# A change to a kernel

A Trainium2 kernel in raw Bass. Each change is traced through the code before it is run; then its result is given, and at the end why.

## The inputs

From the reference program:

~~~python
kernel_name = 'mk_gnn_resnorm_d2_gnn_r8_1ce8ad'
~~~

The reference program's inputs, by name, type and shape:

~~~text
x: float32 [6250, 128]
src: int32 [100000]
dst: int32 [100000]
edge_attr_64: float32 [100000, 64]
edge_weight: float32 [100000]
L0_gnn_We1: float32 [64, 128]
L0_gnn_be1: float32 [128]
L0_gnn_We2: float32 [128, 128]
L0_gnn_be2: float32 [128]
L0_gnn_Wt: float32 [1, 128]
L0_gnn_bt: float32 [128]
L0_gnn_Wn1: float32 [256, 128]
L0_gnn_bn1: float32 [128]
L0_gnn_Wn2: float32 [128, 128]
L0_gnn_bn2: float32 [128]
L1_gnn_W_rel0: float32 [128, 128]
L1_gnn_b_rel0: float32 [128]
L1_gnn_W_root0: float32 [128, 128]
L1_gnn_W_rel1: float32 [128, 128]
L1_gnn_b_rel1: float32 [128]
L1_gnn_W_root1: float32 [128, 128]
~~~

## The kernel

This version passes the check below. Parts that the changes do not touch are left out, as marked.

~~~python
import concourse.bass as bass
from concourse import mybir
from contextlib import ExitStack
def gnn_program(nc, x, src, dst, edge_attr, edge_time, We1, be1, We2, be2, Wt, bt, Wn1, bn1, Wn2, bn2,
                Wr0, br0, Wo0, Wr1, br1, Wo1, out):
    f32, bf16, f16, i32 = mybir.dt.float32, mybir.dt.bfloat16, mybir.dt.float16, mybir.dt.int32
    ALU, ACT, AX = mybir.AluOpType, mybir.ActivationFunctionType, mybir.AxisListType
    P = 128
    N, F = x.shape
    E, CH = edge_attr.shape
    NT = -(-N // P)
    NP = NT * P
    WN = P
    NWIN = NP // WN
    TPG = 4
    GE = TPG * P
    NG = -(-E // GE)
    LAST = E - GE
    REPEATED = NG * GE - E
    U = 4
    assert NG % U == 0 and F == P
    HALVES = 2
    CT = 7
    NCH = NT // CT
    CN = CT * P
    BR = 3
    NODE_ROUND = NG // U - 2 - (NCH - 2) * BR
    LAG = 5
    LAST_DUE = NG - 3
    assert 2 * CH == P and NCH * CT == NT and NCH == 7 and NODE_ROUND > 2 * NCH + 1
    TAIL = N - (NT - 1) * P
# ... lines 32 to 38 stand in the diff
    NS = NG - ND
# ... lines 40 to 50 stand in the diff
    WIDTH = [sum(W[b] for b in blocks) for blocks in PASS_BLOCKS]
    ADDED = [sum(len(blocks) for blocks in PASS_BLOCKS[:p]) for p in range(PASSES + 1)]
# ... lines 53 to 63 stand in the diff
        def sb(name, shape, dt=f32):
            return ctx.enter_context(nc.sbuf_tensor(name, shape, dt))
        def bank(name):
            return ctx.enter_context(nc.psum_tensor(name, [P, 512], f32))
        def sem(name):
            return ctx.enter_context(nc.semaphore(name))
# ... lines 70 to 78 left out
        iota = sb("iota", [P, WN])
# ... lines 80 to 84 left out
        GC = HALVES * P * TPG
        dst_abs, dst_rel, src_idx = sb("dst_abs", [P, GC]), sb("dst_rel", [P, GC]), sb("src_idx", [P, GC], i32)
        base_row = sb("base_row", [1, HALVES * P], i32)
        blk_row = sb("blk_row", [1, NB + 1], i32)
        blk_base = sb("blk_base", [P, NB + 1])
        flag = sb("flag", [1, 1], i32)
        lo, hi, base, over = (sb(n, [P, HALVES]) for n in ("lo", "hi", "base", "over"))
        over1, over_f = sb("over1", [P, 1]), sb("over_f", [1, 1])
        over2, over_f2, span_hi, span_lo, most = sb("over2", [P, 1]), sb("over_f2", [1, 1]), sb("span_hi", [P, NB]), sb("span_lo", [P, 1]), sb("most", [P, 1])
        short_of = sb("short_of", [P, NB])
        past_due = sb("past_due", [P, HALVES, NCH])
        due, late = sb("due", [P, HALVES]), sb("late", [P, HALVES])
        idx = sb("idx", [P, U, TPG], i32)
        rows = sb("rows", [P, U, TPG, F])
        onehot2 = sb("onehot", [P, 2, TPG, WN])
        later = dst_abs[:, :].rearrange("p (v j n) -> p v j n", v=2, j=TPG)
        onehot = [onehot2[:, 0, :, :], onehot2[:, 1, :, :], later[:, 0, :, :], later[:, 1, :, :]]
        rel_w = sb("rel_w", [P, TPG])
        fm = sb("fm", [P, 2, CN])
        nm, done_rows = sb("nm", [P, 2, CT, F]), sb("done_rows", [P, 2, CT, F])
# ... lines 105 to 111 stand in the diff
            size = 4 if dt in (f32, i32) else 2
            for d in shape[1:]:
                size *= d
            assert offset % 32 == 0 and offset + size <= ARENA, (name, offset, size)
            return nc.alloc_sbuf_tensor_at(name, shape, dt, offset=arena_at + offset)
# ... lines 117 to 127 stand in the diff
        OD = shared("OD", [P, 2, 5, AW], f16, V + 22016)
        abuf = shared("abuf", [P, 2, 5, AW], bf16, V + 31840)
        own = shared("own", [P, NT, F], f32, V)
        xs = shared("xs", [P, 2, CT, F], f32, V + 25088)
        OH = shared("OH", [P, 2, NT, 16], f16, V)
        SV = shared("SV", [P, 2, 2, NT, 16], f16, V + 3136)
        prod = shared("prod", [P, NT, TPG], f32, V + 9408)
        rank32 = shared("rank32", [P, TPG], f32, V + 10208)
        rank = shared("rank", [P, TPG], f16, V + 10240)
        OHs = shared("OHs", [P, 2, TPG, NT], f16, V + 10272)
# ... lines 138 to 167 stand in the diff
        diag = shared("diag", [P, HALVES, P], f32, V + 12640)
        eq2 = shared("eq2", [P, LC // TPG, 2], f16, V + 13664)
        eq3 = shared("eq3", [P, LC // TPG, 1], f16, V + 14176)
        B = [bank(f"bank{i}") for i in range(8)]
        ps_t, ps_h, ps_e, ps_z, ps_s, ps_u = B[:6]
        ps_d = ps_s[:, WN:2 * WN]
        ps_run, ps_perm = ps_u[:, 0:NT], ps_u[:, 64:64 + 2 * NT].rearrange("p (a t) -> p a t", a=2)
        tile_banks = (B[1], B[2], B[3], B[5], B[0])
        count_banks = (B[4], B[5], B[6], B[1])
        def pair(i):
# ... lines 178 to 189 left out
        def as_rows(bank_ap, t):
            return bank_ap[:, 0:width(t)].rearrange("p (t f) -> p t f", f=F)
        s = {n: sem(n) for n in (
            "weights", "src_in", "dst_in", "src_cast", "src_turned", "src_ready", "dst_turned", "bounds", "edge_pads", "first_weights", "consts", "ident_zero", "zeroed", "prep", "masked", "lists_ready",
# ... lines 194 to 202 left out
        oh_out = [sem(f"oh_out{u}") for u in range(U)]
        oh_in = [sem(f"oh_in{u}") for u in range(U)]
# ... lines 205 to 231 left out
        def over_steps(eng, step, lags):
            for k in range(2 * U):
                step(k, k % U, k)
            with eng.Fori(2, NG // U) as i:
                for u in range(U):
                    step(i * U + u, u, i)
            for k in range(NG, NG + lags):
                step(k, k % U, k)
        def has(k, lag):
            return not isinstance(k, int) or 0 <= k - lag < NG
# ... lines 242 to 247 left out
        def first_of(ph, general):
            return 0 if general or ph == 0 else ND
        def done_before(ph, general):
            return ph * NG if general or ph == 0 else NG + (ph - 1) * NS
        def message_steps(eng, step, hook, done, lags, last_steps):
            for k in range(FIRST_SB):
                step(k, k % U, k, ("first", k, None))
            def superblock(sb_, c):
                for h in range(SBL):
                    step(FIRST_SB + SBL * sb_ + h, h % U, FIRST_SB // U + BR * sb_ + h // U, (sb_, h, c))
# ... lines 258 to 262 left out
            with eng.Fori(1, NSB - (NCH - 2) - 1) as r:
                superblock(r, None)
            superblock(NSB - (NCH - 2) - 1, None)
            with eng.Fori(0, NCH - 2) as c:
                superblock(c + (NSB - (NCH - 2)), c)
            for h in range(2 * U):
                k = NG - 2 * U + h
                step(k, k % U, k, (NSB, h, NCH - 2))
                hook(NCH - 2, h)
            for k in range(NG, NG + lags):
                step(k, k % U, k, None)
                if k < NG + SBL - 2 * U:
                    hook(NCH - 2, 2 * U + k - NG)
                last_steps(k)
        def units_of(l):
            if l >= IN_SLOTS:
                return range(0)
# ... lines 280 to 286 stand in the diff
        def last_of(n):
            return 1 if n == 0 else 0
        def until_stored(eng, n):
            return lambda c: eng.wait_ge(stored[n + 1][0], 16 * (c + 1))
        block = ctx.enter_context(nc.Block())
        @block.sync
        def _(sp):
# ... lines 294 to 296 left out
            def load_rows(semaphore, frm, c, u):
# ... lines 298 to 301 left out
                else:
                    sp.dma_start(xs[:, u, :, :],
                                 frm[bass.ds(c * CN, CN), :].rearrange("(t p) f -> p t f", p=P)).then_inc(semaphore, 32)
            def store_rows(m, to, c, u):
# ... lines 306 to 309 left out
                else:
                    sp.dma_start(to[bass.ds(c * CN, CN), :].rearrange("(t p) f -> p t f", p=P),
# ... lines 312 to 321 left out
            full = (NG - 1 - P) // 64 * 64
            for to, frm, got in ((src_i, src, "src_in"), (dst_i, dst, "dst_in")):
                one(to[:, 0, :], frm[0:P * GE].rearrange("(q e) -> q e", e=GE), s[got])
                one(to[0:full, 1, :], frm[P * GE:(P + full) * GE].rearrange("(q e) -> q e", e=GE), s[got])
                one(to[full:NG - 1 - P, 1, :], frm[(P + full) * GE:(NG - 1) * GE].rearrange("(q e) -> q e", e=GE), s[got])
                one(to[NG - 1 - P:NG - P, 1, :], frm[LAST:E].rearrange("(q e) -> q e", e=GE), s[got])
# ... lines 328 to 330 left out
            sp.dma_start(x_rows[0:TAIL, NT - 1, :], x[N - TAIL:N, :]).then_inc(x_in[NCH - 1], 16)
            weights = [(w[:, :], d) for w, d in ((we1[0:CH, 0, :], We1), (we1[CH:2 * CH, 1, :], We1), (we2, We2), (wn2, Wn2),
# ... lines 333 to 342 left out
            def edges(g, u, i):
                wait(sp, s["t_done"], g - U + 1)
                first = LAST if isinstance(g, int) and g == NG - 1 else g * GE
                sp.dma_start(ea[:, u, :, :], edge_attr[bass.ds(first, GE), :].rearrange("(p j) c -> p j c", j=TPG)).then_inc(ea_in[u], 16)
                wait_alone(sp, s["sig_done"], g - U + 1)
                sp.dma_start(tsb[:, u, :], edge_time[bass.ds(first, GE)].rearrange("(a e) -> a e", a=1).to_broadcast((P, GE))).then_inc(ts_in[u], 16)
# ... lines 349 to 368 left out
                    wait(sp, node[2]["added"], c - 1)
                    sp.dma_start(xr[:, c % 2, :, :], table[1][rows_of, :].rearrange("(t p) f -> p t f", p=P)).then_inc(residual_in[c % 2], 16)
            def store(n, c, u):
                rows_written(sp, n, c)
# ... lines 373 to 386 stand in the diff
                whole = b - (t == 1 and n == 2)
                first = (NCH - 1) * CN
                sp.dma_start(to[first + a * P:first + whole * P, :].rearrange("(t p) f -> p t f", p=P),
                             done_rows[:, last_of(n), a:whole, :]).then_inc(stored[n + 1][last_of(n)], 16)
                if whole < b:
                    sp.dma_start(to[N - TAIL:N, :], done_rows[0:TAIL, last_of(n), CT - 1, :]).then_inc(stored[n + 1][last_of(n)], 16)
            def any_order():
                with sp.Fori(1, NG // U - 1) as i:
                    for u in range(U):
                        edges(i * U + u, u, i)
                for g in range(NG - U, NG):
# ... lines 398 to 405 left out
            def sorted_order():
                def superblock(b, c):
                    for h in range(SBL):
                        if h == SBL - 1 and c is not None:
                            store(0, c, 0)
                        if c is not None:
                            keep_onehot(FIRST_SB + SBL * b + (h - 2 * U), h % U)
                        edges(FIRST_SB + SBL * b + h, h % U, FIRST_SB // U + BR * b + h // U)
                for k in range(U, FIRST_SB):
                    edges(k, k % U, k // U)
                superblock(0, None)
                with sp.Fori(1, NSB - (NCH - 2)) as b:
                    superblock(b, None)
                with sp.Fori(0, NCH - 2) as c:
                    superblock(c + (NSB - (NCH - 2)), c)
                for h in range(2 * U):
                    g = NG - 2 * U + h
                    keep_onehot(g - 2 * U, g % U)
                    edges(g, g % U, g // U)
                for g in range(NG - 2 * U, NG):
                    keep_onehot(g, g % U)
                    if g == NG - 2 * U + 5:
# ... lines 428 to 435 left out
                for ph in (1, 2):
                    late = 2 * (ph == 2)
                    for l in range(NS):
                        if l >= U:
                            load_onehot(ph, l)
                        if l in (HOOKS - 8, HOOKS - 4):
                            load_chunk(ph, (l - (HOOKS - 8)) // 4)
                        c = chunk_at(l, U)
                        if c is not None and c + 2 < NCH:
                            load_chunk(ph, c + 2)
                        c = chunk_at(l, U + 2 + late)
# ... lines 447 to 455 stand in the diff
                            load_onehot(2, l)
                    for t in BOTH:
                        store_last(ph, t)
                    sp.wait_ge(stored[ph + 1][0], 16 * (NCH // 2 + 2 + (ph == 2)))
# ... lines 460 to 467 left out
        @block.gpsimd
        def _(pool):
            nc.gpsimd.memset(dst_i[:, 1, :], N).then_inc(s["edge_pads"], 1)
            nc.gpsimd.memset(src_i[:, 1, :], 0).then_inc(s["edge_pads"], 1)
            nc.gpsimd.memset(x_rows[:, NT - 1, :], 0.0).then_inc(s["edge_pads"], 1)
# ... lines 473 to 480 left out
            nc.gpsimd.iota(iota[:, :], pattern=[[1, WN]], base=0, channel_multiplier=0,
                           allow_small_or_imprecise_dtypes=True).then_inc(s["consts"], 1)
            nc.gpsimd.iota(win_base[:, :], pattern=[[WN, NWIN]], base=0, channel_multiplier=0,
                           allow_small_or_imprecise_dtypes=True).then_inc(s["consts"], 1)
            nc.gpsimd.iota(past_due[:, :, NCH - 1], pattern=[[P, HALVES]], base=1 - LAST_DUE, channel_multiplier=1,
                           allow_small_or_imprecise_dtypes=True).then_inc(s["consts"], 1)
            nc.gpsimd.iota(past_due[:, :, 0:NCH - 1], pattern=[[P, HALVES], [-BR * U, NCH - 1]], base=1 + LAG - NODE_ROUND * U, channel_multiplier=1,
                           allow_small_or_imprecise_dtypes=True).then_inc(s["consts"], 1)
            nc.gpsimd.memset(eps_c[:, :], EPS).then_inc(s["consts"], 1)
            nc.gpsimd.iota(short_of[:, :], pattern=[[W[0] - W[1], NB]], base=WN - W[0], channel_multiplier=0,
                           allow_small_or_imprecise_dtypes=True).then_inc(s["consts"], 1)
            nc.gpsimd.iota(iota10[:, :, :], pattern=[[1, P + 1], [0, KB]], base=0, channel_multiplier=0,
                           allow_small_or_imprecise_dtypes=True).then_inc(s["build_consts"], 1)
            nc.gpsimd.iota(iota_b[:, :, :], pattern=[[1, NT], [0, 16]], base=0, channel_multiplier=0,
                           allow_small_or_imprecise_dtypes=True).then_inc(s["build_consts"], 1)
            nc.gpsimd.iota(iota_w[:, :], pattern=[[1, BW]], base=0, channel_multiplier=0,
                           allow_small_or_imprecise_dtypes=True).then_inc(s["build_consts"], 1)
            nc.gpsimd.memset(l_pre[:, :], 0.0).then_inc(s["build_consts"], 1)
            nc.gpsimd.memset(tri[:, :], 1.0).then_inc(s["build_consts"], 1)
            nc.gpsimd.memset(ctri[:, :], 1.0).then_inc(s["build_consts"], 1)
            pool.wait_ge(s["build_consts"], 6)
            nc.gpsimd.affine_select(out=tri[:, :], in_=tri[:, :], compare_op=ALU.is_gt, fill=0.0, base=0,
                                    pattern=[[1, P]], channel_multiplier=-1).then_inc(s["build_consts"], 1)
            nc.gpsimd.affine_select(out=ctri[:, :], in_=ctri[:, :], compare_op=ALU.is_ge, fill=0.0, base=0,
                                    pattern=[[-1, P]], channel_multiplier=1).then_inc(s["build_consts"], 1)
            nc.gpsimd.memset(sums[:, :, :], 0.0).then_inc(s["zeroed"], 1)
            pool.wait_ge(s["prep"], 1)
            q = NG - 1 - P
            nc.gpsimd.affine_select(out=dst_g[:, 1, :], in_=dst_g[:, 1, :], compare_op=ALU.is_ge, fill=NOWHERE,
                                    base=GE * 2 * q - REPEATED, pattern=[[1, GE]], channel_multiplier=-GE * 2).then_inc(s["masked"], 1)
            pool.wait_ge(s["list_bits"], 4)
            nc.gpsimd.tensor_copy(l_a[:, :], a_i[:, :]).then_inc(s["pool_lists"], 1)
            nc.gpsimd.tensor_copy(l_c[:, :], c_i[:, :]).then_inc(s["pool_lists"], 1)
            nc.gpsimd.tensor_copy(l_hi[:, :], hi_i[:, :]).then_inc(s["pool_lists"], 1)
            nc.gpsimd.tensor_scalar(l_lo[:, :], lo_i[:, :], 1.0, None, ALU.add).then_inc(s["pool_lists"], 1)
            def listed_gathers(ph):
                for l in range(NG if ph == 0 else NS):
# ... lines 518 to 522 left out
                    for j in range(TPG):
                        nc.gpsimd.indirect_dma_start(
                            rows[:, u, j, :], None, table[ph][:, :],
                            bass.IndirectOffsetOnAxis(ap=src_idx[:, g * TPG + j:g * TPG + j + 1], axis=0)).then_inc(gathered[u], 16)
            def any_gathers(ph):
                def group(l, u):
                    pool.wait_ge(s["idx_ready"], (ph - 1) * NG + l + 1)
                    wait_alone(pool, s["seg_done"], ph * NG + l - U + 1)
                    for j in range(TPG):
                        nc.gpsimd.indirect_dma_start(
                            rows[:, u, j, :], None, table[ph][:, :],
                            bass.IndirectOffsetOnAxis(ap=idx[:, u, j:j + 1], axis=0)).then_inc(gathered[u], 16)
# ... lines 535 to 552 left out
        @block.scalar
        def _(act):
            def stage_idx(ph, l, u, i):
                wait(act, gathered[u], 16 * TPG * (ph * NG // U + (l // U if isinstance(l, int) else i)))
                nc.scalar.copy(idx[:, u, :], src_idx[:, bass.ds(l * TPG, TPG)]).then_inc(s["idx_ready"], 1)
            def keep_perm(b):
                wait_alone(act, s["unit_done"], (b + 1) * GPB)
                nc.scalar.copy(perm_lo[:, bass.ds(b * NT, NT)], ps_perm[:, 0, :])
                nc.scalar.copy(perm_dst[:, bass.ds(b * NT, NT)], ps_perm[:, 1, :]).then_inc(s["perm_out"], 1)
# ... lines 562 to 577 left out
            def step(k, u, i, at=None):
                if has(k, 0):
                    act.wait_ge(s["t_done"], k + 1)
                    wait(act, s["m1_done"], k - 1)
                    nc.scalar.copy(eaT[:, u % 2, :], ps_t[:, 0:GE // 2]).then_inc(s["a_done"], 1)
                if has(k, 1):
# ... lines 584 to 586 left out
                    nc.scalar.activation(h1[:, (u - 1) % 2, :], ps_h[:, :], ACT.Relu, bias=be1_c).then_inc(s["h_done"], 1)
                if has(k, 3):
                    g = k - 3
                    act.wait_ge(s["c_done"], g + 1)
                    m = msg[:, (u - 3) % 2, :, :]
                    nc.scalar.activation(m, m, ACT.Relu).then_inc(s["r_done"], 1)
                if has(k, 1):
                    g = k - 1
                    v = (u - 1) % U
                    use = g // U + 1 if isinstance(g, int) else (i + 1 if u >= 1 else i)
                    act.wait_ge(ts_in[v], 16 * use)
                    wait(act, s["b_done"], g - 1)
                    nc.scalar.activation(tw[:, v % 2, :].rearrange("f (j p) -> f j p", j=TPG),
# ... lines 600 to 609 stand in the diff
                nc.scalar.activation(std[:, v, a:b], mv[:, v, a:b, 1], ACT.Sqrt, bias=eps_c[:, :]).then_inc(node[n]["std"], 1)
            def norm(n, c, u, i, next_too=True, ts=BOTH):
                act.wait_ge(node[n]["shift"], c + 1)
                wait(act, stored[n + 1][u], 16 * i)
# ... lines 614 to 624 left out
            def parts(n, c, u, step, ts=BOTH):
                a, _, b = tiles_of(ts)
                tiles = bass.ds(c * CT + a, b - a) if ts == BOTH else slice((NCH - 1) * CT + a, (NCH - 1) * CT + b)
# ... lines 628 to 633 left out
            def message_hook(c, h):
                if h == 0:
                    act.wait_ge(s["acc_done"], (c * BR + NODE_ROUND) * U - LAG)
                    nc.scalar.copy(fm[:, 0, :], acc_a[:, bass.ds(c * CN, CN)])
                if h == 1:
                    nc.scalar.copy(fm[:, 1, :], degree[:, bass.ds(c * CN, CN)]).then_inc(node[0]["lhs"], 1)
# ... lines 640 to 660 left out
            def node_slot(ph, l):
# ... lines 662 to 664 left out
                if l == NS - 1:
# ... lines 666 to 682 left out
                        norm(2, c, c % 2, c // 2, False)
            def last_chunk(n):
                for t in BOTH:
                    c = NCH - 1 + t
# ... lines 687 to 693 stand in the diff
                        relu_out(NCH - 1 + t, 0, (t,))
                else:
                    act.wait_ge(stored[3][0], 16 * (NCH // 2))
                    last_chunk(2)
# ... lines 698 to 711 left out
            def any_gathers(ph):
# ... lines 713 to 722 left out
                with act.Fori(2 * NCH + 2, NG // U) as i:
# ... lines 724 to 738 left out
            def dense_gathers(ph):
# ... lines 740 to 744 left out
                for l in range(NS):
# ... lines 746 to 755 left out
        def _(pe):
# ... lines 757 to 797 left out
            pe.wait_ge(s["prep"], 2)
            nc.tensor.transpose(B[0][0:1, 0:P], over1[:, :], ident[:, :])
            for h in range(HALVES):
                nc.tensor.transpose(B[0][0:1, (h + 1) * P:(h + 2) * P], base[:, h:h + 1], ident[:, :])
            for h in range(HALVES):
                last = nc.tensor.matmul(B[7][:, h * P:(h + 1) * P], ones[:, :], diag[:, h, :], start=True, stop=True)
            last.then_inc(s["bounds"], 1)
            pe.wait_ge(s["list_masks"], CA + CC)
            pe.wait_ge(s["dst_copied"], 1)
            for b in range(NB):
                for half in range(2):
                    last = nc.tensor.matmul(count_banks[b // 4][0:16 * CA, (b % 4) * P:(b % 4 + 1) * P], MA[:, 2 * b + half, :, :].rearrange("p a c -> p (a c)"),
                                            MC[:, 2 * b + half, :, :].rearrange("p a c -> p (a c)"),
                                            start=(half == 0), stop=(half == 1))
            last.then_inc(s["counted"], 1)
            pe.wait_ge(s["cells_done"], 2)
            nc.tensor.matmul(B[0][0:CA, 0:NB * CC], sel_a[0:16 * CA, :], counts[0:16 * CA, :, :].rearrange("p a b -> p (a b)")[:, 0:NB * CC],
# ... lines 815 to 819 left out
            def count_run(b, i):
                half = i // 4
                pe.wait_ge(s["masks_done"], 2 * b + half + 1)
                if i == 0:
                    wait(pe, s["perm_out"], b)
                nc.tensor.matmul(ps_run, tri[:, :], OHs[:, half, i % 4, :], start=(i == 0), stop=False,
                                 skip_group_check=True).then_inc(s["run_done"], 1)
            def place_unit(b, i):
                half, c = i // 4, (i % 4) * TPG
                pe.wait_ge(s["slots_done"], b * GPB + i + 1)
                nc.tensor.matmul(ps_run, ctri[:, :], OHs[:, half, i % 4, :], start=False, stop=False, skip_group_check=True)
                for j in range(TPG):
                    last = nc.tensor.matmul(ps_perm, SL[:, i % 2, :, j], SV[:, half, :, :, c + j], start=False,
                                            stop=(i == GPB - 1 and j == TPG - 1), skip_group_check=True)
                last.then_inc(s["unit_done"], 1)
            def build(at):
                if at is None:
# ... lines 837 to 857 stand in the diff
                seq = done_before(ph, general) + g
                if ph == 0:
                    wait_alone(pe, s["r_done"], g + 1)
                    data = msg[:, v % 2, :, :]
# ... lines 862 to 865 left out
                def window(oh, signal):
                    if ph == 0:
                        for j in range(TPG):
                            half = oh[:, j, :].bitcast(bf16).rearrange("p (n t) -> p t n", t=2)[:, 1, :]
                            nc.tensor.matmul(ps_d, ones16[:, :], half, start=(j == 0), stop=(j == TPG - 1))
                    for j in range(TPG):
                        last = nc.tensor.matmul(ps_s[:, 0:WN], data[:, j, :], oh[:, j, :], start=(j == 0), stop=(j == TPG - 1))
                    last.then_inc(signal, 1)
                if general:
                    oh = onehot[0]
# ... lines 876 to 880 left out
                else:
                    if ph == 0:
                        pe.wait_ge(s["oh_done"], seq + 1)
                    else:
                        pe.wait_ge(oh_in[v], 16 * oh_uses(ph, g))
                    wait(pe, s["acc_done"], seq)
                    window(onehot[v], s["seg_done"])
            def step_of(general):
                def step(k, u, i, at=None):
                    if has(k, 0):
# ... lines 891 to 893 left out
                        for q in range(TPG // 2):
                            pair_of = ea[:, u, 2 * q:2 * q + 2, :].rearrange("p j c -> p (j c)")
                            last = nc.tensor.transpose(ps_t[:, q * P:(q + 1) * P], pair_of, ident[:, :])
                        last.then_inc(s["t_done"], 1)
                    if has(k, 1):
# ... lines 899 to 901 left out
                        for odd in range(2):
                            to = ps_h[:, :].rearrange("f (q o p) -> f q o p", o=2, p=P)
                            last = nc.tensor.matmul(to[:, :, odd, :], we1[:, odd, :],
                                                    eaT[:, (u - 1) % 2, :].rearrange("c (q p) -> c q p", p=P), start=True, stop=True)
                        last.then_inc(s["m1_done"], 1)
                    if has(k, 2):
# ... lines 908 to 910 left out
                        nc.tensor.matmul(ps_e[:, :], we2[:, :], h1[:, (u - 2) % 2, :], start=True, stop=True).then_inc(s["m2_done"], 1)
# ... lines 912 to 968 left out
            def node_chunk(ph, c, ts=BOTH):
                pe.wait_ge(node[ph]["lhs"], c + 1)
                pe.wait_ge(proj[ph]["fm"], min(c, NCH - 1) + 1)
                if c == 0:
                    pe.wait_ge(s["dense_added"], ph * NB)
# ... lines 974 to 991 left out
            def all_phases(general):
                if general:
                    over_steps(pe, step_of(True), 5)
                    pe.wait_ge(s["acc_done"], NG)
                    over_chunks_unrolled(pe, message_products)
                else:
# ... lines 998 to 1002 left out
                    pe.wait_ge(s["acc_done"], NG)
# ... lines 1004 to 1042 left out
            def use_tiles(ph, n):
                seq, p, q = (ph - 1) * UNITS + n, n // SLOTS, n % SLOTS
                pe.wait_ge(s["tiles_out"], seq + 1)
                if q == 0 and p > 1:
                    pe.wait_ge(s["dense_added"], (ph - 1) * NB + ADDED[p - 1])
# ... lines 1048 to 1078 left out
        def _(dve):
# ... lines 1080 to 1110 left out
            nc.vector.tensor_reduce(hi[:, :], dst_g[:, :, :], AX.X, ALU.max).then_inc(s["prep"], 1)
# ... lines 1112 to 1119 left out
            nc.vector.tensor_scalar(a_i[:, :], listed, 10, None, ALU.logical_shift_right).then_inc(s["list_bits"], 1)
            nc.vector.tensor_scalar(c_i[:, :], listed, 7, 7, ALU.logical_shift_right, ALU.bitwise_and).then_inc(s["list_bits"], 1)
            nc.vector.tensor_scalar(hi_i[:, :], listed, 7, None, ALU.logical_shift_right).then_inc(s["list_bits"], 1)
            nc.vector.tensor_scalar(lo_i[:, :], listed, 127, None, ALU.bitwise_and).then_inc(s["list_bits"], 1)
            dve.wait_ge(s["prep"], 1)
# ... lines 1125 to 1137 left out
            last.then_inc(s["prep"], 1)
            dve.wait_ge(s["pool_lists"], 2)
            for v in range(CA):
                nc.vector.tensor_scalar(MA[:, :, v, :], l_a[:, 0:NB * BC].rearrange("p (h c) -> p h c", c=16), float(v), None, ALU.is_equal).then_inc(s["list_masks"], 1)
            project(0, 5, 1, 2)
            for v in range(CC):
                nc.vector.tensor_scalar(MC[:, :, v, :], l_c[:, 0:NB * BC].rearrange("p (h c) -> p h c", c=16), float(v), None, ALU.is_equal).then_inc(s["list_masks"], 1)
# ... lines 1145 to 1150 left out
            nc.vector.tensor_scalar(blk_base[:, :], B[7][:, 0:GPB * (NB + 1):GPB], float(NP - BW), None, ALU.min).then_inc(s["link"], 1)
# ... lines 1152 to 1170 left out
            nc.vector.tensor_reduce(counts[0:16 * CA, :, :].rearrange("p a b -> p (a b)")[:, 0:NB * CC],
                                    cells[0:16 * CA, :, :, :].rearrange("p a b c -> p (a b) c")[:, 0:NB * CC, :], AX.X, ALU.add).then_inc(s["cells_done"], 1)
# ... lines 1173 to 1185 left out
            nc.vector.tensor_scalar(flag[:, :], over_f[:, :], float(WN), None, ALU.is_ge).then_inc(s["lists_ready"], 1)
# ... lines 1187 to 1205 left out
            def fast_one_hots(l, v, kept_too):
                wait(dve, s["seg_done"], l - U + 1)
                wait(dve, oh_out[v], 16 * kept_too)
                one_hots(None, lambda j: dst_rel[:, bass.ds(l * TPG + j, 1)], v, s["oh_done"])
            def fast_add(ph, l):
                seq = done_before(ph, False) + l
                at = dve.value_load(base_row[0:1, bass.ds(l + first_of(ph, False), 1)], min_val=0, max_val=NP - WN)
                dve.wait_ge(s["seg_done"], seq + 1)
                wait(dve, s["acc_done"], seq)
                if ph == 0:
                    o = sums[:, :, bass.ds(at, WN)]
                    new = ps_s[:, 0:2 * WN].rearrange("p (a n) -> p a n", a=2)
                else:
                    o, new = acc_a[:, bass.ds(at, WN)], ps_s[:, 0:WN]
                nc.vector.tensor_tensor(o, o, new, ALU.add).then_inc(s["acc_done"], 1)
            def spread_out(a, b, half):
                return a[:, bass.ds(b * BC + half * 16, 16)].unsqueeze(1).to_broadcast((P, NT, 16))
            def masks(b, half):
                wait(dve, s["unit_done"], (b - 1) * GPB + 4 * half + 4)
                nc.vector.tensor_tensor(OH[:, half, :, :], iota_b[:, :, :], spread_out(l_hi, b, half), ALU.is_equal).then_inc(s["oh_mask"], 1)
                dve.wait_ge(s["oh_mask"], b * 2 + half + 1)
                with nc.allow_low_precision(reason="whole numbers up to four"):
                    nc.vector.tensor_reduce(OHs[:, half, :, :], OH[:, half, :, :].rearrange("p t (i j) -> p i t j", j=TPG), AX.X, ALU.add)
            def values(b, half):
                nc.vector.tensor_tensor(SV[:, half, 0, :, :], OH[:, half, :, :], spread_out(l_lo, b, half), ALU.mult)
                nc.vector.tensor_tensor(SV[:, half, 1, :, :], OH[:, half, :, :], spread_out(l_dst, b, half), ALU.mult).then_inc(s["masks_done"], 1)
            def rank_unit(b, i):
                half, c, n = i // 4, (i % 4) * TPG, b * GPB + i
                dve.wait_ge(s["run_done"], n + 1)
                nc.vector.tensor_tensor(prod[:, :, :], OH[:, half, :, c:c + TPG], ps_run.unsqueeze(2).to_broadcast((P, NT, TPG)),
                                        ALU.mult).then_inc(s["ranked"], 1)
                dve.wait_ge(s["ranked"], n * 3 + 1)
                nc.vector.tensor_reduce(rank32[:, :], prod[:, :, :].rearrange("p b j -> p j b"), AX.X, ALU.add).then_inc(s["ranked"], 1)
                dve.wait_ge(s["ranked"], n * 3 + 2)
                nc.vector.tensor_tensor(rank[:, :], rank32[:, :], l_pre[:, bass.ds(b * BC + i * TPG, TPG)], ALU.add).then_inc(s["ranked"], 1)
                wait(dve, s["unit_done"], n - 1)
                dve.wait_ge(s["ranked"], n * 3 + 3)
                nc.vector.tensor_tensor(SL[:, i % 2, :, :], iota10[:, 0:P, 0:TPG], rank[:, :].unsqueeze(1).to_broadcast((P, P, TPG)),
                                        ALU.is_equal).then_inc(s["slots_done"], 1)
            def tile_masks(ph, n):
                p, q = n // SLOTS, n % SLOTS
                first, count = 4 * q, 4 if q < SLOTS - 1 else NT - 4 * q
                wait(dve, s["tiles_done"], (ph - 1) * UNITS + n - 1)
                for b, apart, many, a in RUNS[p]:
                    blocks = perm_lo[:, b * NT:(b + (many - 1) * apart + 1) * NT].rearrange("p (b t) -> p b t", t=NT)[:, 0::apart, first:first + count]
                    keys = slice(a * count, (a + many) * count)
                    nc.vector.tensor_tensor(OS[:, n % 2, :, keys].rearrange("p s (b k) -> p s b k", b=many),
                                            iota10[:, 1:P + 1, keys].rearrange("p s (b k) -> p s b k", b=many),
                                            blocks.unsqueeze(1).to_broadcast((P, P, many, count)), ALU.is_equal)
                for k in range(count):
                    for a, b in enumerate(PASS_BLOCKS[p]):
                        at = b * NT + first + k
                        last = nc.vector.tensor_scalar(OD[:, n % 2, k, FIRST_COL[p][a]:FIRST_COL[p][a] + W[b]], iota_w[:, 0:W[b]],
                                                       perm_dst[:, at:at + 1], None, ALU.is_equal)
                last.then_inc(s["tile_masks"], 1)
            def build_early(at):
                if at is None:
# ... lines 1263 to 1292 stand in the diff
                    nc.vector.tensor_scalar(rel_w[:, :], dst_abs[:, bass.ds(g * TPG, TPG)], win_base[:, bass.ds(w, 1)], None,
                                            ALU.subtract).then_inc(s["gen_rel"], 1)
                    dve.wait_ge(s["gen_rel"], seq * NWIN + w + 1)
                    one_hots(None, lambda j: rel_w[:, j:j + 1], 0, s["gen_oh"])
                    dve.wait_ge(signal, value)
                    if ph == 0:
                        o = degree[:, bass.ds(at, WN)]
                        nc.vector.tensor_tensor(o, o, ps_d, ALU.add)
                    o = acc_a[:, bass.ds(at, WN)]
                    nc.vector.tensor_tensor(o, o, ps_s[:, 0:WN], ALU.add).then_inc(s["gen_acc"], 1)
                    dve.wait_ge(s["gen_acc"], seq * NWIN + w + 1)
                with dve.Fori(0, NWIN - 1) as w:
                    window(w, w * WN, s["gen_seg"], seq * (NWIN - 1) + w + 1)
                window(NWIN - 1, (NWIN - 1) * WN, s["seg_done"], seq + 1)
# ... lines 1307 to 1313 stand in the diff
                return c * BR + (2 + (h - 3) // U)
            def step_of(general):
                def step(k, u, i, at=None):
                    if not general and has(k, 5):
# ... lines 1318 to 1321 left out
                    if has(k, 3):
# ... lines 1323 to 1328 left out
                        nc.vector.tensor_tensor(msg[:, v % 2, :, :], ps_z[:, :].rearrange("p (j f) -> p j f", j=TPG),
                                                rows[:, v, :, :], ALU.add).then_inc(s["c_done"], 1)
                    if has(k, 2):
# ... lines 1332 to 1335 left out
                        nc.vector.scalar_tensor_tensor(out=efT[:, u % 2, :], in0=ps_e[:, :], scalar=be2_c, in1=tw[:, u % 2, :],
# ... lines 1337 to 1366 left out
            def messages_and_x(c, v, banks, ts=BOTH, counted=None):
                dve.wait_ge(node[0]["product"], (c if counted is None else counted) + 1)
                for t in ts:
                    a, b = SPAN[t]
                    last = nc.vector.scalar_tensor_tensor(out=nm[:, v, a:b, :], in0=x_rows[:, bass.ds(c * CT + a, b - a), :], scalar=2.0,
# ... lines 1372 to 1484 left out
            def node_slot(ph, l):
                if ph == 1:
# ... lines 1487 to 1489 left out
                    if l == NS - 2:
                        inverse_degree(NCH - 1)
                c = chunk_at(l, 0)
                if c is not None:
                    dve.wait_ge(s["acc_done"], done_before(ph, False) + (c * BR + NODE_ROUND) * U - LAG - ND)
                    chunk_means(ph, c)
                if l == NS - 1:
                    dve.wait_ge(s["acc_done"], done_before(ph, False) + LAST_DUE - ND)
# ... lines 1498 to 1513 left out
                    if c is not None:
                        norm_scale(2, c, c % 2)
            def finish_nodes(ph):
# ... lines 1517 to 1523 stand in the diff
                    moments(2, NCH - 1, 0, (0,))
                    add_residual(NCH, (1,))
                    norm_scale(2, NCH - 1, 0, True, (0,))
                    moments(2, NCH, 0, (1,))
                    norm_scale(2, NCH, 0, True, (1,))
            def all_phases(general):
                table_stored(dve, 0)
                if general:
                    over_steps(dve, step_of(True), 6)
                    dve.wait_ge(s["acc_done"], NG)
                    nodes_any_order(0)
                else:
                    def last_steps(k):
                        if k == NG + 3:
# ... lines 1538 to 1548 left out
            def any_gathers(ph):
# ... lines 1550 to 1560 left out
                with dve.Fori(2 * NCH + 1, NG // U) as i:
                    groups(i)
                dve.wait_ge(proj[ph]["rows"], NCH)
                dve.wait_ge(s["acc_done"], (ph + 1) * NG)
                table_stored(dve, ph)
                nodes_any_order(ph)
            def dense_add(ph, p):
                dve.wait_ge(s["dense_unit"], (ph - 1) * UNITS + (p + 1) * SLOTS)
                for a, b in enumerate(PASS_BLOCKS[p]):
                    n = (ph - 1) * NB + ADDED[p] + a
                    at = dve.value_load(blk_row[0:1, b:b + 1], min_val=0, max_val=NP - BW)
                    wait(dve, s["dense_added"], n)
                    o = acc_a[:, bass.ds(at, W[b])]
# ... lines 1574 to 1628 left out
~~~

## The check

Each version is built for the chip and then run in the instruction-level simulator with its race detector on. The run must end, and the outputs must be finite and agree with the reference within bounds. A version can fail by a data race, a semaphore race, a deadlock, NaN or inf, wrong values, a read of memory that it has not written, or a refusal by the build. The simulator fills memory that was never written with NaN and refuses most reads of bytes that still belong to an earlier tile.

## Change 1, to the kernel above

~~~diff
--- before.py
+++ after.py
@@ -32,7 +32,7 @@
     EPS = 1e-5
     NOWHERE = float(1 << 20)
     NPH = 3
-    NB, GPB = 15, 8
+    NB, GPB = 16, 8
     W = [24 + 22 * b for b in range(NB)]
     BW = max(W)
     ND = NB * GPB
@@ -40,11 +40,12 @@
     BC = GPB * TPG
     LC = (NB + 1) * BC
     FIRST_SB, SBL = 5 * U, 3 * U
-    NSB = NB - 1
+    NSB = NB - 2
+    KEEP = ND - GPB
     assert FIRST_SB + SBL * NSB == NG - 2 * U and ND % U == 0 and NS % U == 0 and BR * U == SBL
-    PASS_BLOCKS = ((4, 14), (5, 13), (6, 12), (7, 11, 1), (8, 10, 0), (2, 3, 9))
-    RUNS = (((4, 10, 2, 0),), ((5, 8, 2, 0),), ((6, 6, 2, 0),), ((7, 4, 2, 0), (1, 1, 1, 2)),
-            ((8, 2, 2, 0), (0, 1, 1, 2)), ((2, 1, 2, 0), (9, 1, 1, 2)))
+    PASS_BLOCKS = ((2, 15), (4, 14), (5, 13), (6, 12), (7, 11), (8, 10, 0), (3, 9, 1))
+    RUNS = (((2, 13, 2, 0),), ((4, 10, 2, 0),), ((5, 8, 2, 0),), ((6, 6, 2, 0),), ((7, 4, 2, 0),),
+            ((8, 2, 2, 0), (0, 1, 1, 2)), ((3, 6, 2, 0), (1, 1, 1, 2)))
     PASSES, SLOTS = len(PASS_BLOCKS), 12
     UNITS = PASSES * SLOTS
     FIRST_COL = [[sum(W[b] for b in blocks[:a]) for a in range(len(blocks))] for blocks in PASS_BLOCKS]
@@ -53,11 +54,12 @@
     AW, KB = max(WIDTH), 3 * 5
     assert AW <= 512 and ADDED[PASSES] == NB and sorted(b for blocks in PASS_BLOCKS for b in blocks) == list(range(NB))
     EARLY = 4
-    HOOKS = NS - 3 * NCH + 2
+    GAP = 2
+    HOOKS = NS - GAP * NCH + 1
     IN_SLOTS = HOOKS - 1
     PARTS = 3
     CA, CC = 7, 8
-    kept = nc.dram_tensor("kept_onehots", (NS, P, TPG * WN), f32, kind="Internal").ap()
+    kept = nc.dram_tensor("kept_onehots", (NG - KEEP, P, TPG * WN), f32, kind="Internal").ap()
     table = [nc.dram_tensor(f"table{i}", (NP, F), f32, kind="Internal").ap() for i in range(NPH)]
     ctx = ExitStack()
     with ctx:
@@ -105,7 +107,7 @@
         stats, mv = sb("stats", [P, 2, CT, 6]), sb("mv", [P, 2, CT, 2])
         std, rstd, shift = (sb(n, [P, 2, CT]) for n in ("std", "rstd", "shift"))
         eps_c = sb("eps_c", [P, 1])
-        ARENA = 104288
+        ARENA = 97216
         arena = sb("arena", [P, ARENA // 4])
         arena_at = nc.sbuf_base - ARENA
         def shared(name, shape, dt, offset):
@@ -117,11 +119,11 @@
         x_rows = shared("x_rows", [P, NT, F], f32, 0)
         x3 = shared("x3", [P, NT, 2, F], bf16, 0)
         x3l = shared("x3l", [P, NT, F], bf16, 25088)
-        iota10 = shared("iota10", [P, P + 1, KB], f16, 37632)
-        iota_w = shared("iota_w", [P, BW], f16, 41504)
-        perm_lo = shared("perm_lo", [P, NB * NT], f16, 42176)
-        perm_dst = shared("perm_dst", [P, NB * NT], f32, 43648)
-        V = 46592
+        perm_dst = shared("perm_dst", [P, NB * NT], f32, 37632)
+        perm_lo = shared("perm_lo", [P, NB * NT], f16, 40768)
+        iota10 = shared("iota10", [P, P + 1, KB], f16, 42336)
+        iota_w = shared("iota_w", [P, BW], f16, 46208)
+        V = 46944
         xo = shared("xo", [P, 2, CT, F], f32, V)
         xr = shared("xr", [P, 2, CT, F], f32, V + 7168)
         OS = shared("OS", [P, 2, P, KB], f16, V + 14336)
@@ -138,30 +140,30 @@
         iota_b = shared("iota_b", [P, NT, 16], f16, V + 11072)
         SL = shared("SL", [P, 2, P, TPG], f16, V + 12640)
         l_hi = shared("l_hi", [P, LC], f16, V + 14688)
-        l_lo = shared("l_lo", [P, LC], f16, V + 15712)
-        l_dst = shared("l_dst", [P, LC], f16, V + 16736)
-        l_pre = shared("l_pre", [P, LC], f16, V + 17760)
-        tri = shared("tri", [P, P], f16, V + 18784)
-        ctri = shared("ctri", [P, P], f16, V + 19040)
-        ea = shared("ea", [P, U, TPG, CH], f32, V + 19296)
-        tsb = shared("tsb", [P, U, GE], f32, V + 23392)
-        eaT = shared("eaT", [2 * CH, 2, GE // 2], f32, V + 31584)
-        h1 = shared("h1", [P, 2, GE], f32, V + 33632)
-        tw = shared("tw", [P, 2, GE], f32, V + 37728)
-        efT = shared("efT", [P, 2, GE], f32, V + 41824)
-        msg = shared("msg", [P, 2, TPG, F], f32, V + 45920)
-        prep = shared("prep", [P, 4, HALVES, GE], f32, V + 33632)
+        l_lo = shared("l_lo", [P, LC], f16, V + 15776)
+        l_dst = shared("l_dst", [P, LC], f16, V + 16864)
+        l_pre = shared("l_pre", [P, LC], f16, V + 17952)
+        tri = shared("tri", [P, P], f16, V + 19040)
+        ctri = shared("ctri", [P, P], f16, V + 19296)
+        ea = shared("ea", [P, U, TPG, CH], f32, V + 19552)
+        tsb = shared("tsb", [P, U, GE], f32, V + 23648)
+        eaT = shared("eaT", [2 * CH, 2, GE // 2], f32, V + 31840)
+        h1 = shared("h1", [P, 2, GE], f32, V + 33888)
+        tw = shared("tw", [P, 2, GE], f32, V + 37984)
+        efT = shared("efT", [P, 2, GE], f32, V + 42080)
+        msg = shared("msg", [P, 2, TPG, F], f32, V + 46176)
+        prep = shared("prep", [P, 4, HALVES, GE], f32, V + 33888)
         dst_i, src_i = prep[:, 0].bitcast(i32), prep[:, 1].bitcast(i32)
         dst_g, src_g = prep[:, 2], prep[:, 3]
         MA = shared("MA", [P, 2 * NB, CA, 16], f16, 25088)
-        MC = shared("MC", [P, 2 * NB, CC, 16], f16, V + 50016)
+        MC = shared("MC", [P, 2 * NB, CC, 16], f16, 32256)
         cells = shared("cells", [P, 4, 4 * CC, 16], f32, 25088)
         hi_i = shared("hi_i", [P, LC], i32, V)
-        lo_i = shared("lo_i", [P, LC], i32, V + 2048)
-        l_a = shared("l_a", [P, LC], f16, V + 4096)
-        l_c = shared("l_c", [P, LC], f16, V + 5120)
-        a_i = shared("a_i", [P, LC], i32, V + 6144)
-        c_i = shared("c_i", [P, LC], i32, V + 8192)
+        lo_i = shared("lo_i", [P, LC], i32, V + 2176)
+        l_a = shared("l_a", [P, LC], f16, V + 4352)
+        l_c = shared("l_c", [P, LC], f16, V + 5440)
+        a_i = shared("a_i", [P, LC], i32, V + 6528)
+        c_i = shared("c_i", [P, LC], i32, V + 8704)
         sel_a = shared("sel_a", [P, CA], f32, V + 10272)
         diag_c = shared("diag_c", [P, 16], f32, V + 10304)
         counts = shared("counts", [P, 4, 4 * CC], f32, V + 10368)
@@ -280,7 +282,7 @@
             many = UNITS - EARLY
             return range(EARLY + l * many // IN_SLOTS, EARLY + (l + 1) * many // IN_SLOTS)
         def chunk_at(l, lag):
-            c, r = divmod(l - HOOKS - lag, 3)
+            c, r = divmod(l - HOOKS - lag, GAP)
             return c if r == 0 and 0 <= c < NCH - 1 else None
         def oh_uses(ph, l):
             return (ph - 1) * (NS // U) + l // U + 1
@@ -373,14 +375,14 @@
                 store_rows(n + 1, table[n + 1] if n < 2 else out, c, u)
             def keep_onehot(g, u):
                 sp.wait_ge(s["oh_done"], g + 1)
-                sp.dma_start(kept[bass.ds(g - ND, 1), :, :].rearrange("a p e -> p (a e)"),
+                sp.dma_start(kept[bass.ds(g - KEEP, 1), :, :].rearrange("a p e -> p (a e)"),
                              onehot[u][:, :, :].rearrange("p j n -> p (j n)")).then_inc(oh_out[u], 16)
             def load_onehot(ph, l):
                 u = l % U
                 if l < U and ph == 1:
-                    sp.wait_ge(oh_out[u], 16 * (NS // U))
+                    sp.wait_ge(oh_out[u], 16 * ((NG - KEEP) // U))
                 sp.wait_ge(s["seg_done"], done_before(ph, False) + l - U + 1)
-                sp.dma_start(onehot[u][:, :, :].rearrange("p j n -> p (j n)"), kept[l, :, :]).then_inc(oh_in[u], 16)
+                sp.dma_start(onehot[u][:, :, :].rearrange("p j n -> p (j n)"), kept[l + ND - KEEP, :, :]).then_inc(oh_in[u], 16)
             def store_last(n, t):
                 rows_written(sp, n, NCH - 1 + t)
                 (a, b), to = SPAN[t], table[n + 1] if n < 2 else out
@@ -447,9 +449,9 @@
                         if c is not None:
                             store(ph, c, c % 2)
                     for c in range(NCH - 1):
-                        if HOOKS + 3 * c + U >= NS and c + 2 < NCH:
+                        if HOOKS + GAP * c + U >= NS and c + 2 < NCH:
                             load_chunk(ph, c + 2)
-                        if HOOKS + 3 * c + U + 2 + late >= NS:
+                        if HOOKS + GAP * c + U + 2 + late >= NS:
                             store(ph, c, c % 2)
                     if ph == 1:
                         for l in range(U):
@@ -600,10 +602,10 @@
                                          tsb[:, v, :].rearrange("f (p j) -> f j p", j=TPG),
                                          ACT.Sigmoid, scale=wt_c, bias=bt_c).then_inc(s["sig_done"], 1)
                 if at is not None and isinstance(at[0], str):
-                    if at[1] == FIRST_SB - 2:
-                        keep_perm(0)
+                    if at[1] in (9, 18):
+                        keep_perm(at[1] // 9 - 1)
                 elif at is not None and at[1] == SBL - 1 and not (isinstance(at[0], int) and at[0] == NSB):
-                    keep_perm(at[0] + 1)
+                    keep_perm(at[0] + 2)
             def deviations(n, c, v, ts=BOTH):
                 a, _, b = tiles_of(ts)
                 act.wait_ge(node[n]["mv"], c + 1)
@@ -687,7 +689,7 @@
                     deviations(n, c, last_of(n), (t,))
                     norm(n, c, last_of(n), 0, False, (t,))
             def finish_nodes(ph):
-                for l in range(NS, HOOKS + 3 * NCH + 5):
+                for l in range(NS, HOOKS + GAP * NCH + 5):
                     node_slot(ph, l)
                 if ph == 1:
                     for t in BOTH:
@@ -837,21 +839,22 @@
                     return
                 b, h, _ = at
                 if isinstance(b, str):
-                    if 2 <= h < 2 + GPB:
-                        place_unit(0, h - 2)
-                    if 1 <= h < 1 + GPB:
-                        count_run(0, h - 1)
+                    for block, start in ((0, 1), (1, 10)):
+                        if start + 1 <= h <= start + GPB:
+                            place_unit(block, h - start - 1)
+                        if start <= h < start + GPB:
+                            count_run(block, h - start)
                     return
                 if isinstance(b, int) and b == NSB:
                     return
                 first = 2 * (h // 3)
                 if h % 3 == 0:
-                    count_run(b + 1, first)
+                    count_run(b + 2, first)
                 elif h % 3 == 1:
-                    place_unit(b + 1, first)
-                    count_run(b + 1, first + 1)
+                    place_unit(b + 2, first)
+                    count_run(b + 2, first + 1)
                 else:
-                    place_unit(b + 1, first + 1)
+                    place_unit(b + 2, first + 1)
             def segment_sum(ph, k, lag, u, i, general):
                 g = k - lag
                 v = (u - lag) % U
@@ -1263,30 +1266,32 @@
                     return
                 b, h, _ = at
                 if isinstance(b, str):
-                    if 2 <= h < 2 + GPB:
-                        rank_unit(0, h - 2)
+                    for block, start in ((0, 1), (1, 10)):
+                        if start + 1 <= h <= start + GPB:
+                            rank_unit(block, h - start - 1)
                     return
                 if h % 3 and not (isinstance(b, int) and b == NSB):
-                    rank_unit(b + 1, 2 * (h // 3) + h % 3 - 1)
+                    rank_unit(b + 2, 2 * (h // 3) + h % 3 - 1)
             def build_late(at):
                 if at is None:
                     return
                 b, h, _ = at
                 if isinstance(b, str):
-                    if h in (0, 3, FIRST_SB - 1):
-                        masks(h // (FIRST_SB - 1), int(h == 3))
-                        values(h // (FIRST_SB - 1), int(h == 3))
+                    for at_step, block, half in ((0, 0, 0), (3, 0, 1), (6, 1, 0), (10, 1, 1), (16, 2, 0)):
+                        if h == at_step:
+                            masks(block, half)
+                            values(block, half)
                     return
                 if isinstance(b, int) and b == NSB:
                     return
                 if h == 1:
-                    masks(b + 1, 1)
+                    masks(b + 2, 1)
                 if h == 3:
-                    values(b + 1, 1)
+                    values(b + 2, 1)
                 if h == 7:
-                    masks(b + 2, 0)
+                    masks(b + 3, 0)
                 if h == 9:
-                    values(b + 2, 0)
+                    values(b + 3, 0)
             def all_windows(ph, g):
                 seq = ph * NG + g
                 def window(w, at, signal, value):
@@ -1307,7 +1312,7 @@
                 dve.sem_inc(s["acc_done"], 1)
             def stored_before(k, u, at):
                 if isinstance(k, int):
-                    return (k - 3 - ND) // U if k - 3 >= ND + U else 0
+                    return (k - 3 - KEEP) // U if k - 3 >= KEEP + U else 0
                 _, h, c = at
                 if c is None:
                     return 0
@@ -1517,7 +1522,7 @@
                 fast_add(ph, NS - 1)
                 dve.wait_ge(s["acc_done"], done_before(ph, False) + NS)
                 chunk_means(ph, NCH, (1,))
-                for l in range(NS, HOOKS + 3 * NCH + 5):
+                for l in range(NS, HOOKS + GAP * NCH + 5):
                     node_slot(ph, l)
                 if ph == 2:
                     add_residual(NCH - 1, (0,))
~~~

### Trace

1. Diff, hunk by hunk.
 - Constants: NB 15→16, KEEP = ND−GPB, NSB = NB−2, seven passes, new RUNS, GAP = 2, new expressions for HOOKS and `kept`.
 - Arena: ARENA 104288→97216; perm_dst, perm_lo, iota10, iota_w and V move; list arrays, edge buffers, MC, hi_i, lo_i, l_a, l_c, a_i, c_i move.
 - chunk_at: divisor GAP. keep/load one-hot: index by KEEP, wait on oh_out.
 - Post-loop loads and stores: GAP. keep_perm: steps 9 and 18, then block b+2.
 - PE and DVE builds: two blocks in the "first" steps, then b+2 and b+3.
 - stored_before: KEEP. finish_nodes bounds on ACT and DVE: GAP.

2. Sizes. The old assert with FIRST_SB = 20, SBL = 12, NSB = 14 gives NG = 196. Now ND = 128, NS = 68, KEEP = 120, NSB = 14 again: 20+168 = 188 = NG−8. 128 and 68 divide by 4. The asserts hold.

3. Passes. W[15] = 354. Widths: (2,15) 422; (4,14), (5,13), (6,12), (7,11) 444 each; (8,10,0) 468; (3,9,1) 358. AW = 468 ≤ 512, one bank. Sorted, the passes give 0..15. `(2,13,2,0)` slices `perm_lo` from 2·NT to 16·NT and takes entries 0 and 13: blocks 2 and 15. `(3,6,2,0)` gives 3 and 9, then key 2 is block 1, matching PASS_BLOCKS order. At most 3·5 keys, so KB = 15 holds.

4. Kept one-hots. The first symbolic superblock with c is b = 9: `keep_onehot(FIRST_SB + SBL * b + (h - 2 * U)` starts at 20+108−8 = 120, row 0. The last, g = 195, is row 75; `kept` has 76 rows. Each slot has 19 stores, and `16 * ((NG - KEEP) // U)` is 16·19. Loads read `l + 8`: group 128 first, row 75 last. Rows 0..7 are stored and never read, harmless. stored_before still counts from 120, as the stores do.

5. Arena in bytes. perm_dst 37632+3136 = 40768; perm_lo +1568 = 42336; iota10 3870 from there ends 46206 ≤ 46208; iota_w ends 46916 ≤ V = 46944, a multiple of 32. After V: l_hi 14688+1088 = 15776, l_lo to 16864, l_dst to 17952, l_pre to 19040, tri to 19296, ctri to 19552, ea to 23648, tsb to 31840, eaT to 33888, h1 to 37984, tw to 42080, efT to 46176, msg to 50272. V+50272 = 97216, exactly ARENA. prep is 33888+16384 = 50272. OD and abuf take 9360 each and fit, ending V+31376 and V+41200. No refusal for space.

6. MC now lies at 32256..40448. Does it clobber anything live? x_rows ends at 25088; MA (7168 bytes) ends at 32256. iota10, written early by GpSimd, starts at 42336. cells spans 25088..33280 and so overlaps MC's first KiB; the cells input comes from the count banks, and the last count matmul increments `counted`; matmuls complete in program order, as the Trainium skill's TensorE page states, so such a wait covers both masks. The wait itself is in omitted lines. perm_dst is over MC's tail, but keep_perm waits `unit_done` 8, signalled by PE long after the counting matmuls. Closed for perm_dst.

7. LC = 17·32 = 544. c_i is now V+8704..V+10880. sel_a (V+10272), diag_c (V+10304) and counts (V+10368..10880) lie inside it; before, c_i ended at V+10240. Is a writer of sel_a unordered with `tensor_copy(l_c[:, :], c_i[:, :])` on GpSimd? DVE has `dve.wait_ge(s["pool_lists"], 2)` before the MA masks, and counts depends on those masks, so counts is ordered. The writers of sel_a and diag_c are not printed: after that wait they are safe, before it they would race or be overwritten. Open, not decided.

8. eq2 is [P,136,2] f16 = 544 bytes, V+13664..14208, while eq3 still begins at V+14176. Thirty-two bytes overlap: eq2's entries for groups 128..135 against eq3's entries for groups 0..15. If eq3 is written second, only block 16's prefixes are damaged, and rank_unit runs only to block 15. If eq2 is written second, eq3's first groups go wrong. The lines using both are omitted. Open.

9. `listed` now reaches groups 128..135, the second half of the turned indices. Block 16 is used only by `masks(b + 3, 0)` at b = 13, whose results no rank consumes. The definition of `listed` and the preceding waits are omitted. The base of group 128 comes from `B[7][:, 0:GPB * (NB + 1):GPB]`, columns 0..128 of the 256 written, covered by `last.then_inc(s["bounds"], 1)`.

10. First-step build, block 0: count 1..8, place 2..9. ACT at k = 9 waits unit_done 8, then raises perm_out to 1. PE at h = 10 runs count_run(1,0), waiting perm_out 1 and masks_done 3 (DVE step 6). count_run(1,4) at h = 14 needs masks_done 4, from step 10. Block 1 places 11..18; keep_perm(1) at 18 waits 16. At k = 20 count_run(2,0) needs perm_out 2 and masks_done 5 (step 16). No cycle.

11. Mask reuse. masks(1,0) at 6 waits unit_done 4 (placed by h = 5). masks(1,1) at 10 waits 8 (h = 9). masks(2,0) at 16 waits 12 (h = 14). masks(2,1) at k = 21 waits 16. The oh_mask waits 1..5 follow issue order. rank for block 0, half 0 ends at h = 5, before OH half 0 is replaced. A middle trip, b = 6: count/place of block 8, keep_perm(8) waits 72. The last, b = 13: block 15, keep waits 128; then masks(16,0) waits 124.

12. Node schedule: HOOKS = 68−14+1 = 55; chunks at 55, 57, .., 65. Units: 80 in slots 0..53. Loads of chunks 0 and 1 at 47 and 51; c+2 at 59+2c, last at 67, inside NS. Phase-1 stores at 61+2c, c ≤ 3 in the loop, and 2c ≥ 7 gives 4 and 5 after it. Phase 2: 63+2c, c ≤ 2, then 3, 4, 5. None lost or doubled. finish_nodes reaches slot 73; chunk 5 at lag 5 is 70.

13. Does spacing 2 break double buffers? Chunk c+2 starts at chunk c's lag 4. Norm waits `stored[n + 1][u]` at 16·i, and its phase-2 store is issued at SP lag 8, with SP about four slots ahead through seg_done. Chunk 5's sums wait for 196−128+(47·4−5)−… : relative 12·5−5 = 55 groups by slot 65, met. The engine lags are partly omitted; the visible waits are by count and carry no GAP.

14. Block widths: 24+22b at 15 continues the same line, and a block beyond its width is caught by the over2/flag test. The build of 16 blocks fills four count banks, `b // 4` ≤ 3, 128 columns each 4·128 = 512.

15. Weighing. Printed counters, indices and passes all come out. The riskiest new accesses are c_i over sel_a/diag_c and eq2 over eq3. For c_i the `pool_lists` wait closes whatever DVE writes after it; for eq2 only the unranked block 16 is damaged if eq3 follows eq2. Neither is certain to fail on the printed lines. A pass is forecast with real doubt; a failure would most likely be a race or wrong values from these overlaps.

Verdict before the run: it passes the check (chance of passing: 62 in 100).

### Result

The version read memory that it had not written, or went out of bounds.

~~~text
RuntimeError: Attempt to read data for sbuf tensor eq2_98 (id: 108) accessed memory that's potentially conflicting with
  - eq3_99 (line 118, 
~~~

## Trying a fix

Step 8 found it: `eq2_98` (id 108) reaches V+14208, while `eq3_99` starts at V+14176; its entry is cut after line 118. `NB` 16 set it off. `eq3` must start at V+14208. Step 7's `c_i` overlaps `sel_a` and `diag_c`; it moves under `MA`.

~~~diff
--- before.py
+++ after.py
@@ -164,5 +164,5 @@
         l_c = shared("l_c", [P, LC], f16, V + 5440)
         a_i = shared("a_i", [P, LC], i32, V + 6528)
-        c_i = shared("c_i", [P, LC], i32, V + 8704)
+        c_i = shared("c_i", [P, LC], i32, 25088)
         sel_a = shared("sel_a", [P, CA], f32, V + 10272)
         diag_c = shared("diag_c", [P, 16], f32, V + 10304)
@@ -170,5 +170,5 @@
         diag = shared("diag", [P, HALVES, P], f32, V + 12640)
         eq2 = shared("eq2", [P, LC // TPG, 2], f16, V + 13664)
-        eq3 = shared("eq3", [P, LC // TPG, 1], f16, V + 14176)
+        eq3 = shared("eq3", [P, LC // TPG, 1], f16, V + 14208)
         B = [bank(f"bank{i}") for i in range(8)]
         ps_t, ps_h, ps_e, ps_z, ps_s, ps_u = B[:6]
~~~

`eq3` then covers V+14208 to V+14480, short of `l_hi` at V+14688, and its start is a multiple of 32. `c_i` takes 25088 to 27264, past `x_rows`; `MA` replaces it only after `pool_lists` 2, which both Pool copies precede. It leaves `sel_a`, `diag_c` and `counts` alone. The main doubt is a fault hidden behind this early stop: the reused mask bytes or the node spacing of 2, whose waits are partly left out. Chance of passing: 77 in 100.

The patched version passed the check.

The run confirms that the build and the simulator accept the arena with `eq3` at V+14208; it was not run on a chip. The patch cures the fault and gives up no part of the change. Moving `c_i` was never tested alone, so no run shows that step 7's overlap needed mending. `c_i` now shares bytes with `MA`, ordered by the printed `pool_lists` wait.

## Why change 1 failed

The rule that decides is the stated check: most reads of bytes that hold another tile's data are refused, even if no later result uses them. With `NB` = 15, `eq2` took 128·2·2 = 512 bytes and ended exactly where `eq3` began, which protected both lines.

A chip does not track tile names. Whether the outputs would suffer there is unclear, as the readers are not printed.

The trace in hindsight. Step 8 found the exact 32 bytes, then stayed "Open". Step 15 set it aside: "for eq2 only the unranked block 16 is damaged if eq3 follows eq2". That weighed damage to final values and assumed that a harmless overwrite would pass. The check refuses the read itself, whoever consumes the result. Both names have `LC // TPG` entries, and the old placement left them exactly adjacent, a sign that both were meant to be live together. That was printed before the run.

Step 5 said "No refusal for space" after adding up other arrays of the arena. The total was right, but it does not show that neighbours are disjoint.

Step 13 printed a broken sum, "196−128+(47·4−5)−…". Relative to `done_before`, the wait is 47·4−5−128 = 55, so its result stands.

Step 9 said that block 16 is used only by `masks(b + 3, 0)`. At b = 13 the printed `values(b + 3, 0)` reads block 16's `l_lo` and `l_dst` as well. No rank consumes those results either, so this slip did not decide the outcome.

To carry over. When a count that sizes arrays in a hand-laid arena grows, recompute every array's end against the next fixed offset, including small arrays the diff leaves alone. Under this checker, where two names live together overlap, a read of one that covers bytes holding the other's data is in most cases refused, even where the overwritten entries seem unused.
